# A change to a kernel

A Trainium2 kernel in raw Bass. Each change is traced through the code before it is run; then its result is given, and at the end why.

## The inputs

From the reference program:

~~~python
kernel_name = 'mk_seq_postln_d1_jaxref_r8_00c926'
~~~

The reference program's inputs, by name, type and shape:

~~~text
L0_attn_src: float32 [4, 1024, 128]
L0_attn_ln1_g: float32 [128]
L0_attn_ln1_b: float32 [128]
L0_attn_ln2_g: float32 [128]
L0_attn_ln2_b: float32 [128]
L0_attn_W1: float32 [128, 512]
L0_attn_b1: float32 [512]
L0_attn_W2: float32 [512, 128]
L0_attn_b2: float32 [128]
L0_ffn_w_q: float32 [128, 2048]
L0_ffn_bn_gamma: float32 [2048]
L0_ffn_bn_beta: float32 [2048]
L0_ffn_keys: float32 [8, 32, 2, 128]
L0_ffn_down_embed: float32 [1024, 128]
L0_ffn_up_embed: float32 [1024, 128]
~~~

## The kernel

This version passes the check below. Parts that the changes do not touch are left out, as marked.

~~~python
import itertools
from contextlib import ExitStack
import concourse.bass as bass
from concourse import mybir
ALU = mybir.AluOpType
ACT = mybir.ActivationFunctionType
AX_X = mybir.AxisListType.X
F32 = mybir.dt.float32
BF16 = mybir.dt.bfloat16
F16 = mybir.dt.float16
P = 128
HEADS = 16
DH = 8
W = 32
WIN = 3 * W
GROUPS = 4
BLOCKS = P // W
VW = DH + 1
FF = 512
FC = FF // P
PK_HEADS = 8
KEYS = 32
TOPK = 8
EXPERTS = KEYS * KEYS
EC = EXPERTS // P
PH = 2 * PK_HEADS
EPS = 1e-5
TERMS = 4
CANDS = 28
GROUP = KEYS // 4
QB = 3
Q_SPLIT = (slice(0, 3 * QB), slice(3 * QB, PH))
MASKED = -1e30
SLACK = 2.0 ** -21
TABLES = "natural_log_exp_and_others"
def attention_and_product_keys(nc, x, x_wrapped, xT_wrapped, ln1_g, ln1_b, ln2_g, ln2_b, w1, b1, w2, b2, w_q, w_qT,
                               gamma, beta, keysT, downT, up, out):
    tokens = x.shape[0]
    NT = tokens // P
    NQ = NT // 4
    PAIRS = NT // 2
    T = xT_wrapped.shape[1]
    ROWS = 100
    FIRST_ROW = 28
    KEY_COLS = 2 * P + 2 * W
    PART = HEADS * KEY_COLS
    CHUNKS = ((0, 2), (2, 4), (4, 8), (8, 12), (12, 16))
    COLS = [slice(2 * P * lo, 2 * P * (hi - 1) + KEY_COLS) for lo, hi in CHUNKS]
    WIDTH = [cols.stop - cols.start for cols in COLS]
    with ExitStack() as ctx:
        def sb(name, shape, dt=F32):
            return ctx.enter_context(nc.sbuf_tensor(name, shape, dt))
        def sem(name):
            return ctx.enter_context(nc.semaphore(name))
        def two(name, shape, dt=F32):
            return [sb(f"{name}{p}", shape, dt) for p in range(2)]
        def two_sems(name):
            return [sem(f"{name}{p}") for p in range(2)]
        ps = ctx.enter_context(nc.psum_tensor("ps", [P, 8, 512], F32))
        terms = nc.dram_tensor("terms", (PAIRS, 5 * DH, PART), BF16, kind="Internal").ap()
        ident = sb("ident", [P, P])
        ident_bf = sb("ident_bf", [P, P], BF16)
        ones = sb("ones", [P, P])
        zeros = sb("zeros", [P, P + 1], BF16)
        minus_half = sb("minus_half", [P, 16])
        fold4 = sb("fold4", [P, W])
        spread4 = sb("spread4", [W, P])
        band = sb("band", [W, WIN])
        mask = sb("mask", [P, 5 * BLOCKS * WIN], BF16)
        ln1_g_col = sb("ln1_g_col", [P, 1])
        ln1_b_col = sb("ln1_b_col", [P, 1])
        b2_col = sb("b2_col", [P, 1])
        out_bias = sb("out_bias", [P, 1])
        ln2_g_all = sb("ln2_g_all", [P, P])
        ln2_b_all = sb("ln2_b_all", [P, P])
        b1_col = sb("b1_col", [P, FC])
        w1_sb = sb("w1_sb", [P, FF])
        w2_sb = sb("w2_sb", [P, FC, P])
        wq_sb = sb("wq_sb", [P, PH * P])
        wqT_sb = sb("wqT_sb", [P, PH, P])
        keysT_sb = sb("keysT_sb", [P, PH, KEYS])
        gamma_sb = sb("gamma_sb", [P, PH])
        beta_sb = sb("beta_sb", [P, PH])
        downT_sb = sb("downT_sb", [P, EXPERTS])
        up_sb = sb("up_sb", [P, EC, P])
        xT = sb("xT", [P, W + tokens + W])
        kept = sb("kept", [P, tokens])
        early = sb("early", [P, PART // 2])
        prod_flat = sb("prod", [P, PART // 2])
        hid_flat = sb("hid", [P, PART // 2])
        q_flat, k_flat = ([flat[:, 0:PART // 2].bitcast(BF16)[0:ROWS] for flat in flats]
                          for flats in ((early, hid_flat), (xT, prod_flat)))
        q_pairs, k_pairs = ([flat[0:ROWS, 0:PART // 2].rearrange("p (h t) -> p h t", h=HEADS) for flat in flats]
                            for flats in ((early, hid_flat), (xT, prod_flat)))
        TILE_KEYS = P + 2 * W
        tile_rows = sb("tile_rows", [P, HEADS * (P + TILE_KEYS)])
        own_rows = [tile_rows[:, p * HEADS * P // 2:(p + 1) * HEADS * P // 2] for p in range(2)]
        key_rows = [tile_rows[:, HEADS * P + p * HEADS * TILE_KEYS // 2:HEADS * P + (p + 1) * HEADS * TILE_KEYS // 2]
                    for p in range(2)]
        q_words, k_words = ([v[0:ROWS].rearrange("p (h t) -> p h t", h=HEADS) for v in rows] for rows in (own_rows, key_rows))
        q_rows, k_rows = ([v.bitcast(BF16)[0:ROWS].rearrange("p (h t) -> p h t", h=HEADS) for v in rows]
                          for rows in (own_rows, key_rows))
        x_pair = two("x_pair", [P, 4, P])
        v_mid = two("v_mid", [P, HEADS, VW])
        v_edge = two("v_edge", [P, HEADS, VW])
        row_max = two("row_max", [P, GROUPS * BLOCKS])
        SCORES = GROUPS * BLOCKS * WIN
        PADDED = GROUPS * BLOCKS * P
        arena = sb("arena", [P, 2 * SCORES + 3 * PADDED])
        shifted = [arena[:, p * SCORES:(p + 1) * SCORES].rearrange("p (k c) -> p k c", c=2 * WIN) for p in range(2)]
        probs_flat = arena[:, 2 * SCORES:2 * SCORES + 2 * PADDED]
        probs = [probs_flat[:, p * PADDED:(p + 1) * PADDED].rearrange("p (k c) -> p k c", c=P) for p in range(2)]
        windows = [probs_flat[:, p * PADDED:(p + 1) * PADDED].rearrange("p (k c) -> p k c", c=2 * P)[:, :, W:W + 2 * WIN]
                   for p in range(2)]
        probsT = [arena[:, 2 * SCORES + 2 * PADDED + g * BLOCKS * P:2 * SCORES + 2 * PADDED + (g + 1) * BLOCKS * P].rearrange(
            "p (b i) -> p b i", b=BLOCKS) for g in range(GROUPS)]
        rdenom = two("rdenom", [P, 8])
        heads_out = two("heads_out", [P, GROUPS, BLOCKS, DH])
        x4 = two("x4", [P, 4, P])
        r1_x1 = sb("r1_x1", [P, 4, 4, P])
        r1 = [r1_x1[:, q] for q in range(2)]
        y1 = [r1_x1[:, 2 + q] for q in range(2)]
        x_lnb = two("x_lnb", [P, 4, P])
        hidT = hid_flat[:, 0:2048].rearrange("p (c i) -> p c i", c=FC)
        x1T = hid_flat[:, 2048:2560]
        r2 = tile_rows[:, 0:512].rearrange("p (a d) -> p a d", a=4)
        x1T_b2 = tile_rows[:, 512:1024]
        x3 = two("x3", [P, 4, P + 1])
        last_terms = sb("last_terms", [P, 3 * WIDTH[4] // 2])
        x_f32 = [arena[:, 0:WIDTH[0]]] + [kept[:, sum(WIDTH[1:c]):sum(WIDTH[1:c + 1])] for c in range(1, 5)]
        x_terms = [flat.bitcast(BF16)[:, 0:3 * n].rearrange("p (a t) -> p a t", a=3) for flat, n in zip(
            (arena[:, 1024:2048], r1_x1[:].rearrange("p a b c -> p (a b c)"), wq_sb[:],
             wqT_sb[:].rearrange("p a d -> p (a d)"), last_terms[:]), WIDTH)]
        stats = sb("stats", [P, 12, 6])
        moments = sb("moments", [P, 12, 2])
        var_eps = sb("var_eps", [P, 12])
        rstd = sb("rstd", [P, 12])
        minus_mean = sb("minus_mean", [P, 4])
        ln3_shift = sb("ln3_shift", [P, 4])
        second_moment = sb("second_moment", [P, P + 1])
        prod = prod_flat[:, 0:PH * P].rearrange("p (a d) -> p a d", a=PH)
        q_mean = sb("q_mean", [P, PH])
        q_mean2 = sb("q_mean2", [P, PH])
        q_var = sb("q_var", [P, PH])
        q_rstd = sb("q_rstd", [P, PH])
        q_scale = sb("q_scale", [P, PH])
        q_shift = sb("q_shift", [P, PH])
        keys_scaled = tile_rows[:, 1024:1536].rearrange("p (a k) -> p a k", a=PH)
        keys_shifted = tile_rows[:, 1536:2048].rearrange("p (a k) -> p a k", a=PH)
        w_sim = tile_rows[:, 2048:2560]
        c_rows = sb("c_rows", [P, PH * KEYS], BF16)
        row_heads = sb("row_heads", [P, P], BF16)
        xT_tile = two("xT_tile", [P, P])
        top = two("top", [P, PH, TOPK])
        top_rel = sb("top_rel", [P, PH, TOPK])
        r3 = prod[:, 0:4, :]
        cand = sb("cand", [P, PK_HEADS, CANDS])
        best = two("best", [P, PK_HEADS, TOPK])
        best_exp = two("best_exp", [P, PK_HEADS, TOPK])
        z = sb("z", [P, PK_HEADS])
        rz = two("rz", [P, PK_HEADS])
        limits = two("limits", [P, PK_HEADS, 10])
        rel_exp = [tile_rows[:, 2560 + 512 * p:3072 + 512 * p].rearrange("p (a k) -> p a k", a=PH) for p in range(2)]
        def halves(flat):
            return [flat[:, p * EXPERTS:(p + 1) * EXPERTS] for p in range(2)]
        left = [v.rearrange("p (i h l) -> p i h l", i=KEYS, h=PK_HEADS) for v in halves(wqT_sb[:].rearrange("p a d -> p (a d)"))]
        right = [v.rearrange("p (j h l) -> p j h l", j=KEYS, h=PK_HEADS) for v in halves(wq_sb[:])]
        leftT = [v.rearrange("p (r i s) -> p r s i", i=KEYS, s=2) for v in halves(hidT[:].rearrange("p c i -> p (c i)"))]
        rightT_flat = halves(r1_x1[:].rearrange("p a b c -> p (a b c)"))
        rightT = [v.rearrange("p (r j s) -> p r s j", j=KEYS, s=2) for v in rightT_flat]
        blocks_of = [arena[:, p * 4 * EXPERTS:(p + 1) * 4 * EXPERTS].rearrange("p (q r j s) -> p q r s j", q=4, j=KEYS, s=2)
                     for p in range(2)]
        blocks_flat = [arena[:, p * 4 * EXPERTS:(p + 1) * 4 * EXPERTS].rearrange("p (q x) -> p q x", q=4) for p in range(2)]
        act = [early[:, p * EXPERTS:(p + 1) * EXPERTS] for p in range(2)]
        gated = halves(prod_flat[:])
        out_tile = two("out_tile", [P, P])
        stats4 = sb("stats4", [P, 6])
        mom4 = sb("mom4", [P, 2])
        var4 = sb("var4", [P, 1])
        rstd4 = sb("rstd4", [P, 1])
        shift4 = sb("shift4", [P, 1])
        weights_in = sem("weights_in")
        late_in = sem("late_in")
        ident_ready = sem("ident_ready")
        consts_ready = sem("consts_ready")
        band_ready = sem("band_ready")
        band_spread = sem("band_spread")
        mask_ready = sem("mask_ready")
        x4_in = two_sems("x4_in")
        x_f32_in = [sem(f"x_f32_in{c}") for c in range(5)]
        x_high = sem("x_high")
        x_rest = sem("x_rest")
        x_mid = sem("x_mid")
        x_split = sem("x_split")
        terms_out = [sem(f"terms_out{c}") for c in range(5)]
        rows_cleared = sem("rows_cleared")
        rows_in = two_sems("rows_in")
        rows_ready = sem("rows_ready")
        x_in = two_sems("x_in")
        mid_ready = sem("mid_ready")
        edge_ready = sem("edge_ready")
        probs_cleared = sem("probs_cleared")
        scores_done = sem("scores_done")
        max_done = sem("max_done")
        shift_done = sem("shift_done")
        exp_done = sem("exp_done")
        pt_done = sem("pt_done")
        pt_copied = sem("pt_copied")
        pv_done = sem("pv_done")
        norm_step = sem("norm_step")
        norm_done = sem("norm_done")
        attn_done = sem("attn_done")
        r1_done = sem("r1_done")
        seq = sem("seq")
        r1_staged = sem("r1_staged")
        xlnb_ready = sem("xlnb_ready")
        stat_step = sem("stat_step")
        var_done = sem("var_done")
        rstd_done = sem("rstd_done")
        shift3_ready = sem("shift3_ready")
        y1_done = sem("y1_done")
        bias_summed = sem("bias_summed")
        x1T_b2_done = sem("x1T_b2_done")
        x1T_done = sem("x1T_done")
        x1T_copied = sem("x1T_copied")
        ff1_done = sem("ff1_done")
        relu_done = sem("relu_done")
        ff2_done = sem("ff2_done")
        x3_done = sem("x3_done")
        x3_kept = sem("x3_kept")
        x3T_done = sem("x3T_done")
        x3T_copied = sem("x3T_copied")
        gram_done = sem("gram_done")
        r2_normed = sem("r2_normed")
        r2_scaled = sem("r2_scaled")
        r3_done = sem("r3_done")
        moment_ready = sem("moment_ready")
        z_banks = sem("z_banks")
        prod_done = sem("prod_done")
        q_step = sem("q_step")
        q_var_done = sem("q_var_done")
        q_rstd_done = sem("q_rstd_done")
        keys_ready = sem("keys_ready")
        c_row_done = sem("c_row_done")
        w_sim_done = sem("w_sim_done")
        c_step = sem("c_step")
        w_sim_copied = sem("w_sim_copied")
        blocks_zeroed = sem("blocks_zeroed")
        xT_in = two_sems("xT_in")
        down_done = sem("down_done")
        gelu_done = sem("gelu_done")
        sim_done = sem("sim_done")
        top_done = sem("top_done")
        rel_done = sem("rel_done")
        relexp_done = sem("relexp_done")
        top_step = sem("top_step")
        cand_ready = sem("cand_ready")
        best_done = sem("best_done")
        bestexp_done = sem("bestexp_done")
        z_done = sem("z_done")
        rz_done = sem("rz_done")
        theta_done = sem("theta_done")
        limits_done = sem("limits_done")
        edges_done = sem("edges_done")
        masked = sem("masked")
        scaled = sem("scaled")
        right_ready = sem("right_ready")
        classes_done = sem("classes_done")
        left_ready = sem("left_ready")
        rightT_done = sem("rightT_done")
        leftT_done = sem("leftT_done")
        blocks_in = two_sems("blocks_in")
        outer_done = sem("outer_done")
        gated_done = sem("gated_done")
        up_done = sem("up_done")
        d_step = sem("d_step")
        d_var = sem("d_var")
        rstd_step = sem("rstd_step")
        d_rstd = sem("d_rstd")
        out_ready = sem("out_ready")
        stored = two_sems("stored")
        N_WEIGHTS = 8
        N_LATE = 7
        block = ctx.enter_context(nc.Block())
        def need(eng, s, n):
            if not isinstance(n, int) or n > 0:
                eng.wait_ge(s, n)
        def hold(eng):
            eng.sem_inc(seq, 1)
        def over_pairs(eng, n, body):
            body(0, True, False)
            with eng.Fori(1, n - 1) as i:
                body(i, False, False)
            body(n - 1, False, True)
        def bcast(ap, dim, n):
            wide = ap.unsqueeze(dim)
            return wide.broadcast_to([n if d == dim else size for d, size in enumerate(wide.shape)])
        def stretch(ap, n):
            return ap.broadcast_to(list(ap.shape[:-1]) + [n])
        def have(t):
            return not isinstance(t, int) or 0 <= t < NT
        def over_tiles(eng, body):
            for i in (-1, 0, 1):
                body(i)
            with eng.Fori(2, PAIRS - 2) as i:
                body(i)
            for i in (PAIRS - 2, PAIRS - 1, PAIRS):
                body(i)
        def tok(t, n=P):
            return bass.ds(t * P, n)
        @block.sync
        def _(sp):
            for c in range(5):
                sp.dma_start(x_f32[c], xT_wrapped[:, COLS[c]]).then_inc(x_f32_in[c], 16)
            def load_weights():
                row = lambda v: v.rearrange("(a d) -> a d", a=1).broadcast_to([P, P])
                col = lambda v: v.rearrange("(d a) -> d a", a=1)
                return iter((
                    (ln1_g_col[:], col(ln1_g)), (ln1_b_col[:], col(ln1_b)), (ln2_g_all[:], row(ln2_g)),
                    (ln2_b_all[:], row(ln2_b)), (b2_col[:], col(b2)),
                    (b1_col[:], b1), (w1_sb[:], w1), (w2_sb[:], w2.rearrange("(c p) d -> p c d", p=P)),
                    (wq_sb[:], w_q), (wqT_sb[:], w_qT), (keysT_sb[:], keysT), (gamma_sb[:], gamma), (beta_sb[:], beta),
                    (downT_sb[:], downT), (up_sb[:], up),
                ))
            def keep_terms(c):
                sp.wait_ge(x_split, c + 1)
                for i in range(*CHUNKS[c]):
                    src = x_terms[c][:, :, 2 * P * (i - CHUNKS[c][0]):2 * P * (i - CHUNKS[c][0]) + KEY_COLS]
                    for at, n in ((0, 3), (3, 2)):
                        dst = terms[i, DH * at:DH * (at + n)].rearrange("(a c) (h t) -> (c h) a t", a=n, t=KEY_COLS)
                        sp.dma_start(dst, src[:, 0:n]).then_inc(terms_out[c], 16)
            def rows(i):
                u = i % 2
                for flat, step in ((q_flat[u], 0), (k_flat[u], DH)):
                    at = terms[i, 0:1]
                    sp.dma_start(flat[FIRST_ROW:ROWS], bass.AP(at.tensor, at.offset, [[PART, 3 * DH], [step * PART, 3],
                                                                                      [1, PART]])
                                 ).then_inc(rows_in[u], 16)
            def x_load(j, u, n=4):
                need(sp, mid_ready, 2 * (j - 1))
                at = x_wrapped[bass.ds(2 * j * P, P), :]
                sp.dma_start(x_pair[u][:, 0:n], bass.AP(at.tensor, at.offset, [[P, P], [2 * W * P, n], [1, P]])
                             ).then_inc(x_in[u], 16)
            weights = load_weights()
            for i in range(PAIRS):
                if i == 0:
                    keep_terms(0)
                    sp.wait_ge(rows_cleared, 4)
                    sp.wait_ge(terms_out[0], 64)
                    rows(0)
                    x_load(0, 0)
                    rows(1)
                    x_load(1, 1)
                    keep_terms(1)
                    continue
                for c in range(1, 5):
                    if i + 1 == CHUNKS[c][0]:
                        sp.wait_ge(terms_out[c], 32 * (CHUNKS[c][1] - CHUNKS[c][0]))
                if i > 1:
                    x_load(i, i % 2)
                if i + 1 < PAIRS:
                    sp.wait_ge(rows_ready, 4 * i)
                    rows(i + 1)
                if i in (1, 3, 4):
                    keep_terms(2 + i // 2)
                if i >= 5:
                    for dst, src in itertools.islice(weights, 0 if i >= 9 else 2):
                        sp.dma_start(dst, src).then_inc(weights_in, 16)
            x_load(PAIRS, 0, 1)
            def b2_loads(i, first, last):
                for q in range(2):
                    n = 2 * i + q
                    need(sp, xlnb_ready, n - 1)
                    sp.dma_start(x4[q][:], x[bass.ds(n * 512, 512), :].rearrange("(a p) d -> p a d", p=P)
                                 ).then_inc(x4_in[q], 16)
                if first:
                    for dst, src in weights:
                        sp.dma_start(dst, src).then_inc(late_in, 16)
            over_pairs(sp, NQ // 2, b2_loads)
            sp.wait_ge(x3T_copied, NQ)
            sp.wait_ge(blocks_zeroed, NQ)
            def x_columns(t, p):
                need(sp, sim_done, t - 1)
                hold(sp)
                sp.dma_start(xT_tile[p][:], xT[:, tok(t)]).then_inc(xT_in[p], 16)
            def fill_blocks(t, p):
                sp.wait_ge(rightT_done, t + 1)
                hold(sp)
                need(sp, outer_done, 2 * (t - 1))
                hold(sp)
                for q in range(4):
                    rows = slice(32 * q, 32 * q + 32)
                    sp.dma_start(blocks_flat[p][rows, q], rightT_flat[p][rows]).then_inc(blocks_in[p], 16)
            def store(t, p):
                sp.wait_ge(out_ready, t + 1)
                hold(sp)
                sp.dma_start(out[tok(t), :], out_tile[p][:]).then_inc(stored[p], 16)
            x_columns(0, 0)
            def d_dma(i):
                for p in range(2):
                    t, o = 2 * i + p, 1 - p
                    if have(t + 3):
                        x_columns(t + 3, o)
                    if have(t - 3):
                        store(t - 3, o)
                    if have(t):
                        fill_blocks(t, p)
            over_tiles(sp, d_dma)
            store(NT - 1, 1)
            for p in range(2):
                sp.wait_ge(stored[p], 16 * PAIRS)
        @block.gpsimd
        def _(pool):
            nc.gpsimd.memset(minus_half[:], -0.5)
            nc.gpsimd.memset(ones[:], 1.0)
            nc.gpsimd.memset(zeros[:], 0.0)
            for q in range(2):
                nc.gpsimd.memset(v_mid[q][:], 1.0)
                nc.gpsimd.memset(v_edge[q][:], 1.0)
                nc.gpsimd.memset(x3[q][:], 1.0)
                nc.gpsimd.memset(limits[q][:], 0.0)
            nc.gpsimd.memset(band[:], 0.0)
            nc.gpsimd.memset(ident[:], 0.0).then_inc(ident_ready, 1)
            pool.wait_ge(ident_ready, 1)
            nc.gpsimd.affine_select(out=ident[:], in_=ident[:], compare_op=ALU.not_equal, fill=1.0, base=0,
                                    pattern=[[-1, P]], channel_multiplier=1).then_inc(ident_ready, 1)
            nc.gpsimd.affine_select(out=band[:], in_=band[:], compare_op=ALU.is_ge, fill=MASKED, base=0,
                                    pattern=[[1, WIN]], channel_multiplier=-1).then_inc(band_ready, 1)
            pool.wait_ge(band_ready, 1)
            nc.gpsimd.affine_select(out=band[:], in_=band[:], compare_op=ALU.is_ge, fill=MASKED, base=2 * W,
                                    pattern=[[-1, WIN]], channel_multiplier=1).then_inc(band_ready, 1)
            for flat in (early, xT, hid_flat, prod_flat):
                nc.gpsimd.memset(flat[0:W, 0:PART // 2], 0.0).then_inc(rows_cleared, 1)
            pool.wait_ge(rows_cleared, 4)
            halves_of = probs_flat.rearrange("p (k c) -> p k c", c=2 * P)
            for gap in (slice(0, W), slice(2 * P - W, 2 * P)):
                nc.gpsimd.memset(halves_of[:, :, gap], 0.0).then_inc(probs_cleared, 1)
            def heads_of(flat):
                return flat.rearrange("p (h d) -> p h d", d=DH)
            def edge_values(t, j, k):
                p, u = k % 2, (k // 2) % 2
                if p == 0:
                    pool.wait_ge(x_in[u], 16 * (j + 1 + k // 4))
                need(pool, pv_done, GROUPS * (t - 1))
                hold(pool)
                nc.gpsimd.tensor_copy(v_edge[p][:, :, 0:DH], heads_of(x_pair[u][:, 2 * p])).then_inc(edge_ready, 1)
            def mid_values(t, k):
                p, u = k % 2, (k // 2) % 2
                pool.wait_ge(edge_ready, t + 1)
                need(pool, r1_done, t - 1)
                hold(pool)
                nc.gpsimd.tensor_copy(v_mid[p][:, :, 0:DH], heads_of(x_pair[u][:, 2 * p + 1])).then_inc(mid_ready, 1)
            def copy_rows(t, j, k):
                p, u = k % 2, k // 2
                if p == 0:
                    pool.wait_ge(rows_in[u], 32 * (j + 1))
                need(pool, scores_done, GROUPS * (t - 1))
                hold(pool)
                at = p * (P // 2)
                nc.gpsimd.tensor_copy(q_words[p], q_pairs[u][:, :, at + W // 2:at + W // 2 + P // 2]).then_inc(rows_ready, 1)
                nc.gpsimd.tensor_copy(k_words[p], k_pairs[u][:, :, at:at + TILE_KEYS // 2]).then_inc(rows_ready, 1)
            def b1_operands(j, first, last):
                for k in range(4):
                    t = 4 * j + k
                    edge_values(t + 1, j, k + 1)
                    if not (last and k > 0):
                        copy_rows(t + 3, j + (k + 3) // 4, (k + 3) % 4)
                    if not (last and k == 3):
                        mid_values(t + 1, k + 1)
            copy_rows(0, 0, 0)
            copy_rows(1, 0, 1)
            edge_values(0, 0, 0)
            mid_values(0, 0)
            copy_rows(2, 0, 2)
            over_pairs(pool, NQ, b1_operands)
            pool.wait_ge(weights_in, 16 * N_WEIGHTS)
            def rsqrt(k, lo, hi):
                pool.wait_ge(var_done, k + 1)
                hold(pool)
                nc.gpsimd.tensor_tensor(rstd[:, 4 * lo:4 * hi], var_eps[:, 4 * lo:4 * hi], minus_half[:, 4 * lo:4 * hi],
                                        ALU.pow).then_inc(rstd_done, 1)
            def ln3_shifts(n, k):
                pool.wait_ge(rstd_done, k + 1)
                hold(pool)
                nc.gpsimd.tensor_tensor(ln3_shift[:], minus_mean[:], rstd[:, 8:12], ALU.mult).then_inc(shift3_ready, 1)
            def x_and_bias(n, i, q):
                pool.wait_ge(x4_in[q], 16 * (i + 1))
                need(pool, r3_done, n - 1)
                hold(pool)
                nc.gpsimd.tensor_tensor(x_lnb[q][:], x4[q][:], bcast(ln2_b_all[:], 1, 4), ALU.add
                                        ).then_inc(xlnb_ready, 1)
            rsqrt(0, 1, 3)
            x_and_bias(0, 0, 0)
            pool.wait_ge(pv_done, GROUPS * NT)
            def b2_pool(i, first, last):
                for q in range(2):
                    n = 2 * i + q
                    rsqrt(2 * n + 1, 2 if last else 1, 2 if first and q == 0 else 3)
                    if not (first and q == 0):
                        ln3_shifts(n - 1, 2 * n + 1)
                    rsqrt(2 * n + 2, 0, 1)
                    if not (last and q == 1):
                        x_and_bias(n + 1, i + q, 1 - q)
                    nc.gpsimd.tensor_copy(arena[:, bass.ds(n * EXPERTS, EXPERTS)].rearrange("p (a d) -> p a d", d=P),
                                          bcast(zeros[:, 0:P], 1, EC)).then_inc(blocks_zeroed, 1)
            over_pairs(pool, NQ // 2, b2_pool)
            rsqrt(2 * NQ + 1, 2, 3)
            ln3_shifts(NQ - 1, 2 * NQ + 1)
            for part, ks in enumerate(Q_SPLIT):
                pool.wait_ge(q_var_done, part + 1)
                hold(pool)
                nc.gpsimd.tensor_tensor(q_rstd[:, ks], q_var[:, ks], minus_half[:, ks], ALU.pow).then_inc(q_rstd_done, 1)
            def tops(t, p):
                pool.wait_ge(top_done, t + 1)
                hold(pool)
                nc.gpsimd.tensor_tensor(top_rel[:], top[p][:], stretch(top[p][:, :, 0:1], TOPK), ALU.subtract
                                        ).then_inc(top_step, 1)
                pool.wait_ge(top_step, t + 1)
                need(pool, best_done, t)
                hold(pool)
                xs, ys = top_rel[:, 0:PK_HEADS, :], top_rel[:, PK_HEADS:PH, :]
                nc.gpsimd.tensor_copy(limits[p][:, :, 2:5:2].rearrange("p h a -> p a h"),
                                      top_rel[:, :, 1].rearrange("p (a h) -> p a h", a=2))
                nc.gpsimd.tensor_copy(limits[p][:, :, 7:10:2], stretch(top_rel[:, 0:PK_HEADS, 1:2], 2))
                nc.gpsimd.tensor_tensor(cand[:, :, 0:16].rearrange("p h (a b) -> p h a b", a=2),
                                        bcast(xs[:, :, 0:2], 3, TOPK), bcast(ys, 2, 2), ALU.add)
                nc.gpsimd.tensor_tensor(cand[:, :, 16:CANDS].rearrange("p h (a b) -> p h a b", b=2),
                                        bcast(xs[:, :, 2:TOPK], 3, 2), bcast(ys[:, :, 0:2], 2, TOPK - 2), ALU.add
                                        ).then_inc(cand_ready, 1)
            def thresholds(t, p):
                pool.wait_ge(best_done, t + 1)
                hold(pool)
                theta = limits[p][:, :, 6:7]
                nc.gpsimd.tensor_scalar(theta, best[p][:, :, TOPK - 1:TOPK], 1.0 + SLACK, -SLACK, ALU.mult, ALU.add
                                        ).then_inc(theta_done, 1)
                pool.wait_ge(theta_done, t + 1)
                hold(pool)
                nc.gpsimd.tensor_tensor(limits[p][:, :, 5:9:3], stretch(theta, 2), limits[p][:, :, 2:5:2], ALU.subtract
                                        ).then_inc(limits_done, 1)
            def scale_right(t, p):
                pool.wait_ge(rz_done, t + 1)
                pool.wait_ge(relexp_done, t + 1)
                hold(pool)
                ey = rel_exp[p][:, PK_HEADS:PH, :]
                nc.gpsimd.tensor_tensor(ey, ey, bcast(rz[p][:], 2, KEYS), ALU.mult).then_inc(scaled, 1)
                pool.wait_ge(scaled, t + 1)
                pool.wait_ge(masked, 2 * t + 1)
                hold(pool)
                nc.gpsimd.tensor_tensor(right[p], right[p], bcast(ey.rearrange("p h j -> p j h"), 3, TERMS), ALU.mult
                                        ).then_inc(right_ready, 1)
            def classes(t, p):
                pool.wait_ge(masked, 2 * t + 2)
                hold(pool)
                nc.gpsimd.tensor_tensor(left[p][:, :, :, 0:TERMS - 1], left[p][:, :, :, 0:TERMS - 1],
                                        left[p][:, :, :, 1:TERMS], ALU.subtract).then_inc(classes_done, 1)
            def scale_left(t, p):
                pool.wait_ge(classes_done, t + 1)
                hold(pool)
                ex = rel_exp[p][:, 0:PK_HEADS, :].rearrange("p h i -> p i h")
                nc.gpsimd.tensor_tensor(left[p][:, :, :, 0:TERMS - 1], left[p][:, :, :, 0:TERMS - 1],
                                        bcast(ex, 3, TERMS - 1), ALU.mult).then_inc(left_ready, 1)
            def last_scale(t):
                pool.wait_ge(d_var, t + 1)
                hold(pool)
                nc.gpsimd.tensor_tensor(rstd4[:], var4[:], minus_half[:, 0:1], ALU.pow).then_inc(rstd_step, 1)
                pool.wait_ge(rstd_step, t + 1)
                hold(pool)
                nc.gpsimd.tensor_scalar(shift4[:], mom4[:, 0:1], rstd4[:], -1.0, ALU.mult, ALU.mult).then_inc(d_rstd, 1)
# ... lines 569 to 585 left out
        def _(pe):
# ... lines 587 to 605 left out
                def edges_of(columns):
                    return columns.rearrange("p (b s c) -> p b s c", s=3, c=W)[:, :, 0:3:2]
# ... lines 608 to 610 left out
            def probs_transpose(t, p, half):
                pe.wait_ge(exp_done, 2 * t + half + 1)
                if half == 0:
                    need(pe, r1_done, t - 1)
                for g in (2 * half, 2 * half + 1):
                    need(pe, pt_copied, GROUPS * t + g - 1)
                    for b in range(BLOCKS):
                        mm = nc.tensor.transpose(ps[:, 4 + g % 2, b * P:(b + 1) * P],
                                                 probs[p][:, g * BLOCKS + b, :], ident[:])
                    mm.then_inc(pt_done, 1)
# ... lines 621 to 635 left out
            def attn_out(t, p, copied):
                pe.wait_ge(norm_done, 2 * t + 2)
                pe.wait_ge(pt_copied, copied)
                for h in range(4):
                    for b in range(BLOCKS):
                        place = ps[32 * b:32 * b + 32, 4, 0:P].rearrange("p (g h d) -> p h g d", g=GROUPS, h=4)
                        mm = nc.tensor.matmul(place[:, h], ident[:, 32 * h:32 * h + 32], heads_out[p][:, :, b, :],
                                              start=True, stop=True)
                mm.then_inc(attn_done, 1)
# ... lines 645 to 659 left out
            for half in range(2):
                scores(0, 0, 0, half)
            over_pairs(pe, PAIRS, b1_pe)
            def y1_transpose(n, q):
                pe.wait_ge(y1_done, n + 1)
                need(pe, x1T_b2_done, n)
                for a in range(4):
                    mm = nc.tensor.transpose(ps[:, 0, a * P:(a + 1) * P], y1[q][:, a, :], ident[:])
                mm.then_inc(x1T_done, 1)
            def hidden_products(n):
                pe.wait_ge(x1T_copied, n + 1)
                for c in range(FC):
                    need(pe, relu_done, FC * n + c - 1)
                    nc.tensor.matmul(ps[:, 1 + c % 2, :], w1_sb[:, c * P:(c + 1) * P], x1T[:], start=True, stop=True
                                     ).then_inc(ff1_done, 1)
            def output_products(n, q):
                pe.wait_ge(x1T_b2_done, n + 1)
                need(pe, r2_normed, n - 1)
                for a in range(4):
                    nc.tensor.matmul(ps[:, 3 + 3 * q, a * P:(a + 1) * P], x1T_b2[:, a * P:(a + 1) * P], ident[:],
                                     start=(a == 0), stop=False, skip_group_check=True)
                pe.wait_ge(relu_done, FC * (n + 1))
                for a in range(4):
                    for c in range(FC):
                        mm = nc.tensor.matmul(ps[:, 3 + 3 * q, a * P:(a + 1) * P], hidT[:, c, a * P:(a + 1) * P],
                                              w2_sb[:, c, :], start=False, stop=(c == FC - 1), skip_group_check=True)
                mm.then_inc(ff2_done, 1)
# ... lines 687 to 695 left out
            def gram_products(n, q):
                pe.wait_ge(x3_done, n + 1)
                for a in range(4):
                    mm = nc.tensor.matmul(ps[:, 5, 0:P + 1], x3[q][:, a, 0:P], x3[q][:, a, :], start=False, stop=True,
                                          skip_group_check=True)
                mm.then_inc(gram_done, 1)
            def x3_transpose(n, q):
                need(pe, x3T_copied, n)
                for a in range(4):
                    mm = nc.tensor.transpose(ps[:, 4, a * P:(a + 1) * P], x3[q][:, a, 0:P], ident[:])
                mm.then_inc(x3T_done, 1)
# ... lines 707 to 746 left out
            def similarities(t, p, i):
                pe.wait_ge(xT_in[p], 16 * (i + 1))
                need(pe, masked, 2 * (t - 1))
                nc.tensor.matmul(ps[:, p, :], xT_tile[p][:], w_sim, start=True, stop=False, skip_group_check=True)
                nc.tensor.matmul(ps[:, p, :], row_heads[:], c_rows[:], start=False, stop=True, skip_group_check=True
                                 ).then_inc(sim_done, 1)
# ... lines 753 to 766 left out
            def down(t):
                for half in range(2):
                    need(pe, gelu_done, 2 * (t - 1) + half + 1)
                    for c in range(4 * half, 4 * half + 4):
                        mm = nc.tensor.matmul(ps[:, 4 + half, (c % 4) * P:(c % 4 + 1) * P],
                                              downT_sb[:, c * P:(c + 1) * P],
                                              xT[:, tok(t)].rearrange("p (q r k) -> p r q k", q=4, k=4),
                                              start=True, stop=True)
                    mm.then_inc(down_done, 1)
            def up_projection(t, p):
                need(pe, out_ready, t - 1)
                nc.tensor.matmul(ps[:, 6 + p, 0:P], ident[:], kept[:, tok(t)], start=True, stop=False)
                pe.wait_ge(gated_done, 2 * t + 2)
                pairs = gated[p].rearrange("p (c k z) -> p c z k", c=EC // 2, z=2)
                for c in range(EC):
                    mm = nc.tensor.matmul(ps[:, 6 + p, 0:P], pairs[:, c // 2, c % 2], up_sb[:, c, :], start=False,
                                          stop=(c == EC - 1))
                mm.then_inc(up_done, 1)
            def d_pe(i):
                for p in range(2):
                    t, o = 2 * i + p, 1 - p
                    if have(t - 1):
                        up_projection(t - 1, o)
                    if have(t + 2):
                        similarities(t + 2, p, i + 1)
                    if have(t + 1):
                        down(t + 1)
                    if have(t):
                        outer(t, p, i)
            over_tiles(pe, d_pe)
        @block.scalar
        def _(a):
            def copy(out_ap, in_ap):
                return nc.scalar.activation(out_ap, in_ap, ACT.Copy)
            for c in range(5):
                a.wait_ge(x_f32_in[c], 16)
                copy(x_terms[c][:, 0], x_f32[c]).then_inc(x_high, 1)
                a.wait_ge(x_rest, c + 1)
                copy(x_terms[c][:, 1], x_f32[c]).then_inc(x_mid, 1)
            def exps(t, p):
                for half in range(2):
                    a.wait_ge(shift_done, 2 * t + half + 1)
                    need(a, pt_done, GROUPS * (t - 2) + 2 * half + 2)
                    s = slice(4 * half, 4 * half + 4)
                    nc.scalar.activation(windows[p][:, s, :], shifted[p][:, s, :], ACT.Exp).then_inc(exp_done, 1)
            def probs_copy(t):
                for g in range(GROUPS):
                    a.wait_ge(pt_done, GROUPS * t + g + 1)
                    need(a, pv_done, GROUPS * (t - 1) + g + 1)
                    copy(probsT[g][:].rearrange("p b i -> p (b i)"), ps[:, 4 + g % 2, :]).then_inc(pt_copied, 1)
            def stage(n, q):
                a.wait_ge(r1_done, 4 * n + 4)
                need(a, y1_done, n - 1)
                copy(r1[q].rearrange("p a d -> p (a d)"), kept[:, bass.ds(n * 512, 512)]).then_inc(r1_staged, 1)
            a.wait_ge(probs_cleared, 2)
            exps(0, 0)
            def b1_act(i, first, last):
                if last:
                    stage(0, 0)
                    stage(1, 1)
                for p in range(2):
                    probs_copy(2 * i + p)
                    if not (last and p == 1):
                        exps(2 * i + p + 1, 1 - p)
            over_pairs(a, PAIRS, b1_act)
            a.wait_ge(weights_in, 16 * N_WEIGHTS)
            def hidden(n):
# ... lines 834 to 856 left out
            def x3T_copy(n):
                a.wait_ge(x3T_done, n + 1)
                for k in range(4):
                    last = copy(xT[:, bass.ds(n * 512 + k * P, P)].rearrange("p (q r c) -> p r q c", q=4, c=4),
                                ps[:, 4, k * P:(k + 1) * P].rearrange("p (r q c) -> p r q c", q=4, c=4))
                last.then_inc(x3T_copied, 1)
            a.wait_ge(bias_summed, 1)
            hidden(0)
            def b2_act(i, first, last):
                for q in range(2):
                    n = 2 * i + q
                    if not last:
                        stage(n + 2, q)
                    if not (last and q == 1):
                        hidden(n + 1)
                    if not first:
                        x3T_copy(n - 2)
                    if not (first and q == 0):
                        normalise3(n - 1, 1 - q)
# ... lines 876 to 879 left out
            def gelus(t, p):
                need(a, gated_done, 2 * (t - 1))
                for half in range(2):
                    a.wait_ge(down_done, 2 * t + half + 1)
                    nc.scalar.activation(
                        act[p][:, half * 512:(half + 1) * 512].rearrange("p (j k s) -> p j s k", j=2, s=2),
                        ps[:, 4 + half, :].rearrange("p (j s k) -> p j s k", j=2, s=2), ACT.Gelu_apprx_tanh
                    ).then_inc(gelu_done, 1)
            def best_exps(t, p):
                a.wait_ge(best_done, t + 1)
                nc.scalar.activation(best_exp[p][:], best[p][:], ACT.Exp).then_inc(bestexp_done, 1)
            def rel_exps(t, p):
                a.wait_ge(rel_done, t + 1)
                need(a, left_ready, t - 1)
                nc.scalar.activation(rel_exp[p].rearrange("p a k -> p (a k)"), ps[:, p, :], ACT.Exp
                                     ).then_inc(relexp_done, 1)
            def last_norm(t, p, i):
                a.wait_ge(d_rstd, t + 1)
                need(a, stored[p], 16 * i)
                nc.scalar.activation(out_tile[p][:], ps[:, 6 + p, 0:P], ACT.Identity, bias=shift4[:], scale=rstd4[:]
                                     ).then_inc(out_ready, 1)
# ... lines 901 to 903 left out
            def d_act(i):
                for p in range(2):
                    t, o = 2 * i + p, 1 - p
                    if have(t + 1):
                        rel_exps(t + 1, o)
                        best_exps(t + 1, o)
                    if have(t - 2):
                        last_norm(t - 2, p, i - 1)
                    if have(t + 1):
                        gelus(t + 1, o)
                        a.preload_act_table_set(TABLES)
            over_tiles(a, d_act)
        @block.vector
        def _(v):
            V = nc.vector
# ... lines 919 to 925 left out
            def split_x(c):
                v.wait_ge(x_high, c + 1)
                V.tensor_tensor(x_f32[c], x_f32[c], x_terms[c][:, 0], ALU.subtract).then_inc(x_rest, 1)
                v.wait_ge(x_mid, c + 1)
                V.tensor_tensor(x_terms[c][:, 2], x_f32[c], x_terms[c][:, 1], ALU.subtract).then_inc(x_split, 1)
            split_x(0)
            v.wait_ge(band_spread, 1)
# ... lines 933 to 937 left out
            def shift(t, p, half):
                at = 8 * half
                sc = ps[:, 2 * half:2 * half + 2, 0:BLOCKS * WIN].rearrange("p a (b c) -> p a b c", c=WIN)
                mx = row_max[p][:, at:at + 8]
                v.wait_ge(scores_done, GROUPS * t + 2 * half + 2)
                V.tensor_reduce(mx.rearrange("p (a b) -> p a b", a=2), sc, AX_X, ALU.max).then_inc(max_done, 1)
                v.wait_ge(max_done, 2 * t + half + 1)
                need(v, exp_done, 2 * (t - 2) + half + 1)
                V.tensor_tensor(shifted[p][:, at // 2:at // 2 + 4, :].rearrange("p (a u) (w c) -> p a (u w) c", a=2, w=2), sc,
                                bcast(mx.rearrange("p (a b) -> p a b", a=2), 3, WIN), ALU.subtract
                                ).then_inc(shift_done, 1)
            def normalise(t, p, half):
                pv = ps[:, 6 + half, 0:8 * VW].rearrange("p (k c) -> p k c", c=VW)
                n = 2 * t + half
                v.wait_ge(pv_done, GROUPS * t + 2 * half + 2)
                V.reciprocal(rdenom[half][:], pv[:, :, DH]).then_inc(norm_step, 1)
                v.wait_ge(norm_step, n + 1)
                if half == 0:
                    need(v, attn_done, t - 1)
                V.tensor_tensor(heads_out[p][:, 2 * half:2 * half + 2].rearrange("p g b d -> p (g b) d"), pv[:, :, 0:DH],
                                bcast(rdenom[half][:], 2, DH), ALU.mult).then_inc(norm_done, 1)
            def residual(t, p):
                v.wait_ge(attn_done, t + 1)
                v.wait_ge(mid_ready, t + 1)
                V.tensor_tensor(kept[:, tok(t)].rearrange("p (h d) -> p h d", d=DH),
                                ps[:, 4, 0:P].rearrange("p (h d) -> p h d", d=DH), v_mid[p][:, :, 0:DH], ALU.add
                                ).then_inc(r1_done, 1)
            for c in range(1, 5):
                split_x(c)
            shift(0, 0, 0)
            shift(0, 0, 1)
            def ln_stats(norm, src):
                for a in range(4):
                    last = V.bn_stats(stats[:, 4 * norm + a, :], src[:, a, :])
                return last
            def ln_moments(k, lo, hi, ln3=None):
# ... lines 974 to 982 left out
                V.tensor_scalar(var_eps[:, 4 * lo:4 * hi], moments[:, 4 * lo:4 * hi, 1], EPS, None, ALU.add
                                ).then_inc(var_done, 1)
            def ln_apply(norm, src, dst, done):
                for a in range(4):
                    j = 4 * norm + a
                    last = V.tensor_scalar(dst[:, a, :], src[:, a, :], moments[:, j, 0:1], rstd[:, j:j + 1],
                                           ALU.subtract, ALU.mult)
                last.then_inc(done, 1)
            def ln1_stats(n, q, place=1):
                v.wait_ge(r1_staged, n + 1)
                return ln_stats(place, r1[q])
            def ln1_apply(n, q, place=1):
                need(v, x1T_done, n - 1)
                ln_apply(place, r1[q], y1[q], y1_done)
            def ln2_stats(n, q):
                v.wait_ge(ff2_done, n + 1)
                return ln_stats(0, ps[:, 3 + 3 * q, :].rearrange("p (a d) -> p a d", a=4))
            def ln2_apply(n, q):
                ln_apply(0, ps[:, 3 + 3 * q, :].rearrange("p (a d) -> p a d", a=4), r2, r2_normed)
                v.wait_ge(r2_normed, n + 1)
                V.tensor_tensor(r2, r2, bcast(ln2_g_all[:], 1, 4), ALU.mult).then_inc(r2_scaled, 1)
                v.wait_ge(r2_scaled, n + 1)
                v.wait_ge(xlnb_ready, n + 1)
                need(v, x3_done, n)
                V.tensor_tensor(r3, r2, x_lnb[q][:], ALU.add).then_inc(r3_done, 1)
            def ln3_stats(n):
                v.wait_ge(r3_done, n + 1)
                return ln_stats(2, r3)
            def b1_dve(i, first, last):
# ... lines 1012 to 1017 left out
                for p in range(2):
# ... lines 1019 to 1026 left out
                    if last and p == 0:
                        v.wait_ge(rstd_done, 1)
                        ln1_apply(0, 0)
            over_pairs(v, PAIRS, b1_dve)
            residual(NT - 1, 1)
            ln1_apply(1, 1, 2)
# ... lines 1033 to 1055 left out
            def q_moments(b):
                n = min(QB, PH - QB * b)
                v.wait_ge(z_banks, b + 1)
                z3 = ps[:, b, 0:n * (P + 1)].rearrange("p (k c) -> p k c", c=P + 1)
                V.tensor_copy(q_mean[:, QB * b:QB * b + n], z3[:, :, P])
                V.tensor_tensor(prod[:, QB * b:QB * b + n, :], z3[:, :, 0:P], wqT_sb[:, QB * b:QB * b + n, :], ALU.mult
                                ).then_inc(prod_done, 1)
            def q_sums(b):
                n = min(QB, PH - QB * b)
                v.wait_ge(prod_done, b + 1)
                return V.tensor_reduce(q_var[:, QB * b:QB * b + n], prod[:, QB * b:QB * b + n, :], AX_X, ALU.add)
            def q_variance(part):
                ks = Q_SPLIT[part]
                V.tensor_tensor(q_mean2[:, ks], q_mean[:, ks], q_mean[:, ks], ALU.mult).then_inc(q_step, 1)
                v.wait_ge(q_step, 3 * part + 2)
                V.tensor_tensor(q_var[:, ks], q_var[:, ks], q_mean2[:, ks], ALU.subtract).then_inc(q_step, 1)
                v.wait_ge(q_step, 3 * part + 3)
                V.tensor_scalar(q_var[:, ks], q_var[:, ks], 0.0, EPS, ALU.max, ALU.add).then_inc(q_var_done, 1)
# ... lines 1074 to 1112 left out
            def top_keys(t, p):
                v.wait_ge(sim_done, t + 1)
                need(v, cand_ready, t - 1)
                hold(v)
                for k in range(PH):
                    last = V.max(top[p][:, k, :], ps[:, p, k * KEYS:(k + 1) * KEYS])
                last.then_inc(top_done, 1)
                v.wait_ge(top_done, t + 1)
                sims = ps[:, p, :].rearrange("p (a k) -> p a k", a=PH)
                V.tensor_tensor(sims, sims, stretch(top[p][:, :, 0:1], KEYS), ALU.subtract).then_inc(rel_done, 1)
            def top_pairs(t, p):
                v.wait_ge(cand_ready, t + 1)
                hold(v)
                for h in range(PK_HEADS):
                    last = V.max(best[p][:, h, :], cand[:, h, :])
                last.then_inc(best_done, 1)
            def edges(t, p):
                v.wait_ge(limits_done, t + 1)
                V.tensor_reduce(limits[p][:, :, 0:2], limits[p][:, :, 6:10].rearrange("p h (a e) -> p h a e", e=2), AX_X,
                                ALU.min).then_inc(edges_done, 1)
            def normaliser(t, p):
                v.wait_ge(bestexp_done, t + 1)
                V.tensor_reduce(z[:], best_exp[p][:], AX_X, ALU.add).then_inc(z_done, 1)
                v.wait_ge(z_done, t + 1)
                need(v, scaled, t - 1)
                V.reciprocal(rz[p][:], z[:]).then_inc(rz_done, 1)
            def masks(t, p):
                sims = ps[:, p, :].rearrange("p (a h k) -> p a k h", a=2, h=PK_HEADS)
                v.wait_ge(relexp_done, t + 1)
                V.tensor_tensor(right[p], bcast(sims[:, 1], 3, TERMS), bcast(limits[p][:, :, 3:7], 1, KEYS), ALU.is_ge
                                ).then_inc(masked, 1)
                v.wait_ge(edges_done, t + 1)
                V.tensor_tensor(left[p], bcast(sims[:, 0], 3, TERMS), bcast(limits[p][:, :, 0:4], 1, KEYS), ALU.is_ge
                                ).then_inc(masked, 1)
            def turn_right(t, p, i):
                v.wait_ge(right_ready, t + 1)
                need(v, blocks_in[p], 64 * i)
                V.transpose(rightT[p].rearrange("p r s j -> p j r s"), right[p].rearrange("p j h l -> p j (h l)")
                            ).then_inc(rightT_done, 1)
            def turn_left(t, p):
                v.wait_ge(left_ready, t + 1)
                need(v, outer_done, 2 * (t - 1))
                V.transpose(leftT[p].rearrange("p r s i -> p i r s"), left[p].rearrange("p i h l -> p i (h l)")
                            ).then_inc(leftT_done, 1)
            def gate(t, p):
                v.wait_ge(gelu_done, 2 * t + 2)
                need(v, up_done, t - 1)
                out4, act4 = (b.rearrange("p (j a x) -> p j a x", j=EC // 2, a=2) for b in (gated[p], act[p]))
                for half in range(2):
                    v.wait_ge(outer_done, 2 * t + half + 1)
                    V.tensor_tensor(out4[:, :, half], ps[:, 2 + half, :].rearrange("p (j x) -> p j x", j=EC // 2),
                                    act4[:, :, half], ALU.mult).then_inc(gated_done, 1)
            def last_moments(t, p):
                v.wait_ge(up_done, t + 1)
                V.bn_stats(stats4[:], ps[:, 6 + p, 0:P]).then_inc(d_step, 1)
                v.wait_ge(d_step, 2 * t + 1)
                need(v, out_ready, t)
                hold(v)
                V.bn_aggr(mom4[:], stats4[:]).then_inc(d_step, 1)
                v.wait_ge(d_step, 2 * t + 2)
                V.tensor_scalar(var4[:], mom4[:, 1:2], EPS, None, ALU.add).then_inc(d_var, 1)
# ... lines 1174 to 1194 left out
_OUT = ((4, 1024, 128), "float32")
def kernel(**inputs):
# ... lines 1197 to 1201 left out
    arrays = {
        "x": x,
        "x_wrapped": np.concatenate([x[-2 * W:], x, x[:2 * W]]),
        "xT_wrapped": np.concatenate([x[-W:], x, x[:W]]).reshape(-1, HEADS, DH).transpose(2, 1, 0).reshape(P, -1),
        "ln1_g": a["L0_attn_ln1_g"], "ln1_b": a["L0_attn_ln1_b"],
        "ln2_g": a["L0_attn_ln2_g"], "ln2_b": a["L0_attn_ln2_b"],
# ... lines 1208 to 1217 left out
    args = [nc.dram_tensor(k, v.shape, mybir.dt.from_np(v.dtype), kind="ExternalInput").ap() for k, v in arrays.items()]
    out = nc.dram_tensor("out", (4096, 128), F32, kind="ExternalOutput").ap()
# ... lines 1220 to 1223 left out
~~~

## The check

Each version is built for the chip and then run in the instruction-level simulator with its race detector on. The run must end, and the outputs must be finite and agree with the reference within bounds. A version can fail by a data race, a semaphore race, a deadlock, NaN or inf, wrong values, a read of memory that it has not written, or a refusal by the build. The simulator fills memory that was never written with NaN and refuses most reads of bytes that still belong to an earlier tile. The race detector takes semaphore waits and drains, with what follows from them, as order. Queue order serves between TensorE's matmuls and transposes, except in the row-tile case below; on another engine it does not order a compute instruction's write after an earlier compute instruction's read, whatever the distance. It also counts as data races, when nothing orders them, two engines on one PSUM bank and 32-partition quadrant, reads included; two matmuls from different row tiles of one tiling mode into one bank and quadrant; and two Pool instructions in which different Q7 cores both read or both write the same 16 partitions, the cores being counted from each operand's start partition. A wait on an engine's compute instruction covers its earlier compute instructions. Most reads of SBUF or PSUM bytes last written under another tensor's name are refused, padding included.

## Change 1, to the kernel above

~~~diff
--- before.py
+++ after.py
@@ -192,7 +192,7 @@
         x_rest = sem("x_rest")
         x_mid = sem("x_mid")
         x_split = sem("x_split")
-        terms_out = [sem(f"terms_out{c}") for c in range(5)]
+        terms_out = [sem(f"terms_out{c}") for c in range(4)]
         rows_cleared = sem("rows_cleared")
         rows_in = two_sems("rows_in")
         rows_ready = sem("rows_ready")
@@ -322,15 +322,16 @@
                     (wq_sb[:], w_q), (wqT_sb[:], w_qT), (keysT_sb[:], keysT), (gamma_sb[:], gamma), (beta_sb[:], beta),
                     (downT_sb[:], downT), (up_sb[:], up),
                 ))
-            def keep_terms(c):
+            def keep_terms(i):
+                c = next(c for c in range(5) if i < CHUNKS[c][1])
                 sp.wait_ge(x_split, c + 1)
-                for i in range(*CHUNKS[c]):
-                    src = x_terms[c][:, :, 2 * P * (i - CHUNKS[c][0]):2 * P * (i - CHUNKS[c][0]) + KEY_COLS]
-                    for at, n in ((0, 3), (3, 2)):
-                        dst = terms[i, DH * at:DH * (at + n)].rearrange("(a c) (h t) -> (c h) a t", a=n, t=KEY_COLS)
-                        sp.dma_start(dst, src[:, 0:n]).then_inc(terms_out[c], 16)
+                src = x_terms[c][:, :, 2 * P * (i - CHUNKS[c][0]):2 * P * (i - CHUNKS[c][0]) + KEY_COLS]
+                for at, n in ((0, 3), (3, 2)):
+                    dst = terms[i, DH * at:DH * (at + n)].rearrange("(a c) (h t) -> (c h) a t", a=n, t=KEY_COLS)
+                    sp.dma_start(dst, src[:, 0:n]).then_inc(terms_out[i % 4], 16)
             def rows(i):
                 u = i % 2
+                sp.wait_ge(terms_out[i % 4], 32 * (i // 4 + 1))
                 for flat, step in ((q_flat[u], 0), (k_flat[u], DH)):
                     at = terms[i, 0:1]
                     sp.dma_start(flat[FIRST_ROW:ROWS], bass.AP(at.tensor, at.offset, [[PART, 3 * DH], [step * PART, 3],
@@ -345,24 +346,23 @@
             for i in range(PAIRS):
                 if i == 0:
                     keep_terms(0)
+                    keep_terms(1)
                     sp.wait_ge(rows_cleared, 4)
-                    sp.wait_ge(terms_out[0], 64)
+                    sp.wait_ge(terms_out[1], 32)
                     rows(0)
                     x_load(0, 0)
                     rows(1)
                     x_load(1, 1)
-                    keep_terms(1)
+                    keep_terms(2)
+                    keep_terms(3)
                     continue
-                for c in range(1, 5):
-                    if i + 1 == CHUNKS[c][0]:
-                        sp.wait_ge(terms_out[c], 32 * (CHUNKS[c][1] - CHUNKS[c][0]))
                 if i > 1:
                     x_load(i, i % 2)
                 if i + 1 < PAIRS:
                     sp.wait_ge(rows_ready, 4 * i)
                     rows(i + 1)
-                if i in (1, 3, 4):
-                    keep_terms(2 + i // 2)
+                if i + 3 < PAIRS:
+                    keep_terms(i + 3)
                 if i >= 5:
                     for dst, src in itertools.islice(weights, 0 if i >= 9 else 2):
                         sp.dma_start(dst, src).then_inc(weights_in, 16)
~~~

### Trace

1. Hunks in the diff's order.
 - Semaphores: `terms_out` shrinks from 5 to 4 entries.
 - `keep_terms`: takes a pair index `i`, computes chunk `c`, waits `x_split`, issues two stores into `terms[i]`, and increments `terms_out[i % 4]` by 16 each.
 - `rows`: gains `sp.wait_ge(terms_out[i % 4], 32 * (i // 4 + 1))` before its two loads.
 - Loop, `i == 0`: `keep_terms(0)`, `keep_terms(1)`, a wait on `terms_out[1]` for 32, then `keep_terms(2)` and `keep_terms(3)` at the end.
 - Loop, later trips: the per-chunk wait is removed, and `keep_terms(i + 3)` is issued for `i + 3 < PAIRS` in place of whole chunks at 1, 3 and 4.

2. Sizes. The output is (4096, 128), so NT = 32 and PAIRS = 16. `CHUNKS` covers pairs 0-1, 2-3, 4-7, 8-11 and 12-15. The expression `next(c for c in range(5) if i < CHUNKS[c][1])` gives 0 for i = 1, 1 for i = 2, 2 for i = 4, 3 for i = 11 and 4 for i = 15. The generator's `c` is its own name, and `i` is a Python int at every call, so the index arithmetic is static. The `src` slice and the `dst` rearrangement are the old ones with the same `i` and `c`. For i = 15 the slice starts at 256 * 3 and ends at 768 + KEY_COLS, which is exactly `WIDTH[4]`. Each of the 16 pairs is therefore stored once, with unchanged operands.

3. Is `terms_out[4]` still named anywhere? The whole sync block is printed, and every use in it is now `i % 4` or `[1]`. No other printed block names it, and nothing is assumed about lines left out.

4. Semaphore counts, trip by trip.
 - Trip 0: `keep_terms(0)` brings entry 0 to 32 and `keep_terms(1)` brings entry 1 to 32. SP waits for entry 1 at 32, then `rows(0)` waits for entry 0 at 32 and `rows(1)` for entry 1 at 32. Then pairs 2 and 3 are stored on entries 2 and 3.
 - Trip 1: `rows(2)` waits for entry 2 at 32, whose stores were issued in trip 0. Then `keep_terms(4)` heads entry 0 to 64.
 - Trip 3: `rows(4)` waits for entry 0 at 32 * 2 = 64, met by pairs 0 and 4. Then `keep_terms(6)`.
 - Trip 7: `rows(8)` waits for entry 0 at 96, from pairs 0, 4 and 8; pair 8 was issued in trip 5.
 - Trip 12: `keep_terms(15)` is the last store.
 - Trip 14: `rows(15)` waits for entry 3 at 128, from pairs 3, 7, 11 and 15. Trip 15 issues no rows.
 Every wait has its stores issued earlier on the same queue, so no count falls short.

5. Can a wait be met by the wrong increments? The Trainium skill's page "DMA: Bandwidth & Descriptors" warns that two DMAs in flight sharing a semaphore can fill each other's count, and that only the full total means all has landed. Here two stores of one pair share an entry, but the wait asks for their whole 32. The danger would be pair j + 4 in flight while pair j is awaited on the same entry. `keep_terms(j + 4)` is issued in trip j + 1, after `rows(j + 2)`; `rows(j)` has waited in trip j - 1 (trip 0 for j = 0 and 1). At most one pair per entry is ever outstanding at a wait. The wait `32 * (i // 4 + 1)` is the full total issued so far on that entry, which settles it.

6. Does `rows(i)` read only what pair i stored? The access starts at `terms[i, 0:1]` with `[[PART, 24], [step * PART, 3], [1, PART]]`. With step 8 the highest row is 23 + 16 = 39, and `terms` has 5 * 8 = 40 rows per pair. The two stores cover rows 0-23 and 24-39. So all 40 rows are written and awaited before the read, and no neighbouring pair is touched. The removed chunk wait guarded this same read; the wait inside `rows` stands directly before the loads.

7. Are the stores' sources written in time? `keep_terms` waits `x_split >= c + 1`. DVE increments that after writing term 2, having waited for `x_high` and `x_mid`, which cover terms 0 and 1 from ACT. `keep_terms(4)` in trip 1 needs 3, `keep_terms(8)` in trip 5 needs 4, and `keep_terms(12)` in trip 9 needs 5.

8. Could those waits form a cycle? `for c in range(1, 5): split_x(c)` stands before `shift(0, 0, 0)` on DVE, and the ACT split loop comes first on ACT. Both depend on `x_f32_in`, whose loads are the first five on SP. The lines 933-937 between are left out; the position of the printed splits is unchanged. The old code also waited for 3 in trip 1. The later waits are reached only after tiles have passed `shift`, so all five splits are already done. No cycle appears.

9. The stores now run later, so who overwrites the sources? 
 - `x_terms[0]` lies in `arena[:, 1024:2048]`, shared with `shifted`. Both stores of chunk 0 are awaited before `rows(0)`, so `shift(0, ...)` follows through `rows_in`, `rows_ready` and `scores_done`. The explicit wait on `terms_out[1]` matters here, since pair 1 is also in that buffer.
 - `x_terms[1]` lies in `r1_x1`, written by `stage` first in the last `b1_act` trip. ACT has by then run `exps(30, 0)`, which needs scores from `rows(15)` and hence all earlier waits on SP. (The body of `scores` is partly left out; its dependence on `rows_ready` is not assumed alone: `copy_rows` and the printed chain of `rows_ready >= 4 * i` stay as they were.)
 - `x_terms[2]` is `wq_sb` and `x_terms[3]` is `wqT_sb`.

10. Do the weight loads strike those two? Trips 5 to 8 take two weights each, eight in all: up to `w1_sb` and `w2_sb`, none of them in the term buffers. While `keep_terms(8)` through `keep_terms(11)` read `wqT_sb` in trips 5-8, nothing writes it. `wq_sb` and `wqT_sb` are loaded in the first `b2_loads`, after SP has waited in `rows(4)` to `rows(11)` for every store from them. `N_WEIGHTS = 8` still matches. `last_terms` has no later writer.

11. The lateness of stores could touch `kept`, where `x_f32[1..4]` live and `residual` writes. The stores read `x_terms`, never `x_f32`, so `kept` is untouched by the move. `x_load` lost a preceding wait in trips 1, 3, 7 and 11, but it reads `x_wrapped` and keeps its own wait on `mid_ready`.

12. Weighing. No fault survives. The riskiest new access is the late store from `wq_sb`/`wqT_sb` before the weights land there, closed by `sp.wait_ge(terms_out[i % 4], 32 * (i // 4 + 1))` in SP's own order. The forecast is that the version passes.

Verdict before the run: it passes the check (chance of passing: 95 in 100).

### Result

The version passed the check. It also gave the right result on a Trainium2 chip.

## Why change 1 passed

A near version failed with a data race:

~~~text
RaceCondition: Single-core race (core 0)
WRITE(arena) without proper synchronization with prior op READ(arena) that updates terms_out1 to 16, but this WRITE only waited on terms_out1 >= 0. The prior op is SDMA packets on HWDGE queue of SP (qSPDynamicHW) engines 0,1,2,3,4,5,6,7,8,9,10,11,12,13,14,15 (#10 on engine 0).
Prior Instruction I-66 :  SP DMACopy wait:S[x_split]>=1 out=[dt.bfloat16@terms_set+204800:[[320, 128], [40960, 3], [1, 320]]] in=[dt.bfloat16@arena_set+2304:[[18432, 128], [576, 3], [1, 320]]] queue=qSPDynamicHW mode=Copy oob_is_err=True cce_op=AluOpType.bypass single_packet=False ant_dge_precooked=True  update:S[terms_out1]+=16
[cut]
~~~

From that version to this one:

~~~diff
--- before.py
+++ after.py
@@ -347,8 +347,9 @@
                 if i == 0:
                     keep_terms(0)
+                    keep_terms(1)
                     sp.wait_ge(rows_cleared, 4)
+                    sp.wait_ge(terms_out[1], 32)
                     rows(0)
                     x_load(0, 0)
-                    keep_terms(1)
                     rows(1)
                     x_load(1, 1)
~~~

The easiest place to break is `arena`. `x_terms[0]` lies in `arena[:, 1024:2048]` and holds 3 × 576 bf16, so it covers words 1024 to 1887. `shifted[0]` is words 0 to 1535 and `shifted[1]` is 1536 to 3071, so DVE's `shift` writes over it.

The first shift is let through by `rows(0)`: its loads raise `rows_in`, `copy_rows` raises `rows_ready`, then come the scores and `scores_done` (the body of `scores` is partly left out). All stores from chunk 0 must therefore land before the loads of `rows(0)`. The old code had `sp.wait_ge(terms_out[0], 64)` for its four stores. Here `sp.wait_ge(terms_out[1], 32)` covers pair 1, and the wait inside `rows` covers pair 0.

The near version put `keep_terms(1)` after `rows(0)` without that wait. Its message names the read: source offset 2304 is 2048 + 256, pair 1's slice, and destination offset 204800 is 40 × 5120, `terms[1]`. The write to `arena` had waited only for `terms_out1 >= 0`; that it is `shift` is likely, as the printed part does not name it. The rule is the check's own: a write on another engine must be ordered after the earlier read, by semaphore waits and drains and what follows from them.

Later pairs are safe because `rows(i)` waits for the full total issued on its entry, and any next writer of their source buffers comes only after those waits.

The trace in hindsight. Step 9 decided it: it saw that pair 1 shares the `arena` buffer and named the wait on `terms_out[1]`. Step 12 then ranked the `wq_sb`/`wqT_sb` access as riskiest; the near version broke at `arena` instead.

Step 9, "Both stores of chunk 0": there are four, two per pair for two pairs. Step 11, "`x_load` lost a preceding wait in trips 1, 3, 7 and 11": trip 1 issues no `x_load`, because of `if i > 1`; the true trips are 3, 7 and 11.

Step 8 passed over the left-out lines 933-937, step 9 rested partly on the unprinted body of `scores`, and step 3 on the printed blocks only; the pass settles those for the simulator, and the chip run gave the right result.

To carry over. When stores out of a reused buffer are split or delayed, check that each one is awaited before the load whose chain releases the buffer's next writer, including stores of data which that load does not itself read.
